# A change to a kernel

A Trainium2 kernel in raw Bass. Each change is traced through the code before it is run; then its result is given, and at the end why.

## The inputs

From the reference program:

~~~python
kernel_name = 'mk_macaron_d1_jaxref_r8_b0f5b7'
~~~

The reference program's inputs, by name, type and shape:

~~~text
L0_attn_x: float32 [16, 256, 128]
L0_attn_W_attn: float32 [128, 384]
L0_attn_b_attn: float32 [384]
L0_attn_W_proj: float32 [128, 128]
L0_attn_b_proj: float32 [128]
L0_ffn_Wg: float32 [16, 128]
L0_ffn_bg: float32 [16]
L0_ffn_Wgu: float32 [16, 128, 256]
L0_ffn_bgu: float32 [16, 256]
L0_ffn_Wd: float32 [16, 128, 128]
L0_ffn_bd: float32 [16, 128]
~~~

## The kernel

This version passes the check below. Parts that the changes do not touch are left out, as marked.

~~~python
from contextlib import ExitStack
import numpy as np
import concourse.bass as bass
from concourse import mybir
F32 = mybir.dt.float32
F32R = mybir.dt.float32r
BF16 = mybir.dt.bfloat16
I32 = mybir.dt.int32
U32 = mybir.dt.uint32
ALU = mybir.AluOpType
ACT = mybir.ActivationFunctionType
AX = mybir.AxisListType
P = 128
B, T, C = 16, 256, 128
N = B * T
NT = N // P
QUAD = 4
NQ = NT // QUAD
GROUPS = ((0, 1), (1, 2), (2, 4), (4, 8))
GROUPS_2 = tuple((q, q + 1) for q in range(NQ))
MERGED = NQ - 2
E, TOPK, F = 16, 2, 128
SIDES = 2
QSIDE = NQ // SIDES
TSIDE = NT // SIDES
REGION = N // SIDES + P
TILES = TSIDE * TOPK + E
TABW = 2 * TILES
LAST = C - 1
# ... lines 30 to 42 left out
QT = T // P
# ... lines 44 to 50 left out
ROUTED = {
# ... lines 52 to 56 left out
    "ranks": (24, 32, 40, 48, 52, 58),
# ... lines 58 to 68 left out
def shape_constants():
# ... lines 70 to 75 left out
    for g in range(SIDES):
# ... lines 77 to 85 left out
    for g in range(2):
        for part in range(MAXP):
            for half in range(2):
                k[half * HALF + part * 2 + g, K_SEL + g * P:K_SEL + (g + 1) * P] = 1
# ... lines 90 to 92 left out
        self.eng, self.sem, self.count, self.turns = eng, sem, 0, 0
# ... lines 94 to 106 left out
def build_block(nc, x, w_g, g_last, w_gu, up_last, w_d, b_d, attn_last, b_proj, w_attn, w_proj, konst, out):
    ctx = ExitStack()
    with ctx:
        def sb(name, shape, dt=F32):
            return ctx.enter_context(nc.sbuf_tensor(name, shape, dt))
        def sem(name):
            return ctx.enter_context(nc.semaphore(name))
        banks = ctx.enter_context(nc.psum_tensor("banks", [P, 8, 512], F32))
        bank = [banks[:, i, :] for i in range(8)]
        rows_dram = nc.dram_tensor("rows_by_expert", (P + SIDES * E * REGION, C), F32, kind="Internal").ap()
        stack_dram = [[nc.dram_tensor(f"{n}_by_part{i}", (P, PARTS, QUAD * P), BF16, kind="Internal").ap() for i in range(2)] for n in "qk"]
        results_dram = [nc.dram_tensor(f"results_by_tile{g}", (TILES * P, C), F32, kind="Internal").ap() for g in range(SIDES)]
        xs = sb("x_resident", [P, QT + NT, C])
        xr = xs[:, QT:, :]
# ... lines 121 to 129 left out
        bias_hi = sb("bias_hi", [1, C], BF16)
        bias_mid = sb("bias_mid", [1, C], BF16)
        bias_lo = sb("bias_lo", [1, C], BF16)
        bias3 = sb("bias3", [3, C], BF16)
# ... lines 134 to 138 left out
        mv = sb("mv", [P, NT, 2])
        veps = sb("veps", [P, NT])
        rstd = sb("rstd", [P, NT])
        neghalf = sb("neghalf", [P, NT])
        xnT = sb("xnT", [P, 2, QUAD * P])
        lg = sb("lg", [P, NQ, QUAD, E])
# ... lines 145 to 149 left out
        macc = sb("macc", [P, NQ + SIDES, E], BF16)
        msum = sb("msum", [P, NQ, E])
        gap = sb("gap", [P, NT])
        rank = sb("rank", [P, NQ, QUAD, E])
        rsel = sb("rsel", [P, NQ, QUAD * TOPK, E])
# ... lines 155 to 163 left out
        delta = sb("delta", [P, SIDES, E])
# ... lines 165 to 170 left out
        tab = sb("tab", [1, SIDES, TABW], I32)
# ... lines 172 to 189 left out
        shift = sb("shift", [P, NT])
# ... lines 191 to 214 left out
        def rows_of(f, q):
            at = NT * C + q * QUAD * C if f == 0 else SLOTS * QT * GRP * VW + 3 * GRP * P + q * QUAD * C
            if at + QUAD * C > NT * TOPK * C:
                return last_row
            return by_token[:, at:at + QUAD * C].rearrange("p (n c) -> p n c", c=C)
        def before(q):
            return q + q // QSIDE
# ... lines 222 to 235 left out
        def cum_bank(p):
            return bank[7][:, 0:2 * E] if p < SIDES else counts_bank(p)[:, P + E:P + 3 * E]
        def routed(n, step):
            return ROUTED[step].index(n) if n in ROUTED[step] else None
        def reads_until(n):
            return sum(at <= n for step in ("logits", "ranks") for at in ROUTED[step]) + 2 * (n >= TABLE_COUNTS) + (n >= TABLE_SUMS)
# ... lines 242 to 245 left out
        s_x = [sem(f"s_x{i}") for i in range(NQ)]
        s_bias3 = sem("s_bias3")
        s_setup = sem("s_setup")
# ... lines 249 to 252 left out
        s_rstd = sem("s_rstd")
        s_xn = sem("s_xn")
        s_xnTp = sem("s_xnTp")
        s_xnT = sem("s_xnT")
        s_logit = sem("s_logit")
        s_mask = sem("s_mask")
        s_rank = sem("s_rank")
        s_pos = sem("s_pos")
        s_scat = [sem(f"s_scat{g}") for g in range(SIDES)]
# ... lines 262 to 280 left out
        s_got = [sem(f"s_got{i}") for i in range(NQ)]
# ... lines 282 to 284 left out
        s_asetup = sem("s_asetup")
        s_read = sem("s_read")
        a_comb = sem("a_comb")
        a_half = sem("a_half")
        a_mid = sem("a_mid")
        a_got = sem("a_got")
        a_veps = sem("a_veps")
        a_rstd = sem("a_rstd")
# ... lines 293 to 298 stand in the diff
        a_high = [sem(f"a_{n}_high") for n in "qk"]
        a_rest = [sem(f"a_{n}_rest") for n in "qk"]
        a_low = [sem(f"a_{n}_low") for n in "qk"]
        a_spread = [sem(f"a_{n}_spread") for n in "qk"]
        a_v = sem("a_v")
        a_vs = sem("a_vs")
        a_s = sem("a_s")
        a_s_late = sem("a_s_late")
# ... lines 307 to 354 left out
        def _(sp):
            sp.dma_start(xr[:, 0:QUAD, :], x_t[:, 0:QUAD, :]).then_inc(s_x[0], 16)
            sp.dma_start(kc[:, 0:K_Z], konst[:, 0:K_Z]).then_inc(s_const, 16)
            for q in range(1, NQ):
                if q == 3:
                    sp.dma_start(kc[:, K_Z:], konst[:, K_Z:]).then_inc(s_masks, 16)
                sp.dma_start(xr[:, QUAD * q:QUAD * q + QUAD, :], x_t[:, QUAD * q:QUAD * q + QUAD, :]).then_inc(s_x[q], 16)
            sp.dma_start(bias_in[:, :], b_proj).then_inc(s_bias3, 16)
            w_of_expert = w_all.rearrange("p (e w) -> p e w", e=E)
            sp.dma_start(w_of_expert[:, :, 0:2 * F], w_gu.rearrange("p (e w) -> p e w", e=E)).then_inc(s_wexp, 16)
            sp.dma_start(gu_last[:, :], up_last.partition_broadcast(P)).then_inc(s_wexp, 16)
            sp.dma_start(w_in[:, :], w_attn).then_inc(s_watt, 16)
            sp.dma_start(w_in_last[:, :], attn_last.partition_broadcast(P)).then_inc(s_watt, 16)
            sp.dma_start(w_of_expert[:, :, 2 * F:EW], w_d.rearrange("p (e w) -> p e w", e=E)).then_inc(s_wexp, 16)
            sp.dma_start(w_of_expert[:, :, EW:WB], b_d.rearrange("e c -> (e c)").partition_broadcast(P).rearrange("p (e c) -> p e c", e=E)).then_inc(s_wexp, 16)
            sp.dma_start(w_out[:, :], w_proj).then_inc(s_watt, 16)
# ... lines 371 to 379 stand in the diff
                for k in range(2):
                    sp.dma_start(tab[0:1, g, k * TILES:(k + 1) * TILES], tabc[0:TILES, k:k + 1]).then_inc(s_tab, 16)
                sp.wait_ge(s_tab, 32 * (p + 1))
            def load(p, t, k, rows):
                beyond_first(sp, s_xTp, p * PAIRS + (t * DUOS + (k + 1 - DUOS)))
                for i in range(2):
                    u = 2 * k + i
                    sp.dma_start(xt[:, u, :], rows_dram[bass.ds(rows[k % 2 * 2 + i], P), :]).then_inc(s_xt[u], 16)
            def load_turn(p, t):
                for k in range(DUOS):
                    if k % 2 == 0:
                        rows = registers(nc, sp, tab[0:1, p % SIDES, bass.ds(t * UNROLL + (TILES + 2 * k), 4)], SIDES * E * REGION)
                    load(p, t, k, rows)
            def experts(p):
                if p == SIDES:
# ... lines 395 to 400 left out
            for f in range(2):
                first, second = 2 * f, 2 * f + 1
                if f == 1:
                    stack_rest(sp)
                table_of(first)
                if f == 0:
                    sp.wait_ge(s_zero, 16)
                sp.wait_ge(s_scat[0], 16 * TOPK * TSIDE * (f + 1))
                load_turn(first, 0)
# ... lines 410 to 415 stand in the diff
                load_turn(second, 0)
                experts(second)
                if f == 0:
                    stack_pair(sp, 0, 0)
            for q in range(NQ):
                sp.wait_ge(s_comb, q + 1)
                sp.dma_start(out_t[:, QUAD * q:QUAD * q + QUAD, :], xr[:, QUAD * q:QUAD * q + QUAD, :]).then_inc(s_out, 16)
            sp.wait_ge(s_out, 16 * NQ)
        @block.gpsimd
        def _(pool):
            nc.gpsimd.memset(zeros[:, :], 0.0).then_inc(s_pool, 1)
            nc.gpsimd.memset(neghalf[:, :], -0.5).then_inc(s_pool, 1)
            nc.gpsimd.memset(by_token.rearrange("p (n c) -> p n c", c=C)[:, NT:, LAST:C], 1.0)
# ... lines 429 to 436 left out
            def gather(q, to, done, those, paces=None):
                for j in those:
# ... lines 439 to 441 left out
                    pool.indirect_dma_start(
                        out=to[:, j, :], out_offset=None,
                        in_=results_dram[q // QSIDE], in_offset=bass.IndirectOffsetOnAxis(ap=tilepos[:, c:c + 1], axis=0)).then_inc(done, 16)
            def gather_pair(x, those, paces):
                if x % QSIDE == 0 and those[0] == 0:
                    stored(x // QSIDE)
# ... lines 448 to 451 left out
            def weigh(x):
                pool.wait_ge(a_got, (x + 1) * (16 * QUAD * TOPK))
                nc.gpsimd.tensor_tensor(yg_of_token, yg_of_token, wts[:, :, x * QUAD:(x + 1) * QUAD].rearrange("p k n -> p n k").unsqueeze(3).to_broadcast([P, QUAD, TOPK, C]),
                                        ALU.mult).then_inc(a_half, 1)
            def add_result(x, k):
                mine = xr[:, x * QUAD:(x + 1) * QUAD, :]
# ... lines 458 to 465 left out
            def root_of_pair(x):
                pool.wait_ge(a_veps, x + 1)
                nc.gpsimd.tensor_tensor(a_rs[:, :], a_ve[:, :], neghalf[:, 0:QUAD], ALU.pow).then_inc(a_rstd, 1)
                if x > 1:
                    pool.wait_ge(a_rstd, x + 1)
                    nc.gpsimd.tensor_tensor(a_shift[:, :], a_less[:, :], a_rs[:, :], ALU.mult).then_inc(a_moved, 1)
# ... lines 472 to 477 left out
            def root(f, group, lo, hi):
                pool.wait_ge(s_veps, f * len(GROUPS) + group + 1)
                ts = slice(lo * QUAD, hi * QUAD)
                nc.gpsimd.tensor_tensor(rstd[:, ts], veps[:, ts], neghalf[:, ts], ALU.pow).then_inc(s_rstd, 1)
                if f == 1 and lo < MERGED:
                    pool.wait_ge(s_rstd, len(GROUPS) + group + 1)
                    nc.gpsimd.tensor_tensor(shift[:, ts], less[:, ts], rstd[:, ts], ALU.mult).then_inc(s_moved, 1)
            def scatter(f, those, paces=None):
                for j in those:
                    q, c = j // (QUAD * TOPK), j
                    if j % (QUAD * TOPK) == 0:
                        pool.wait_ge(s_pos, f * NQ + q + 1)
                    if paces is not None:
                        pool.wait_ge(*paces[j - those[0]])
                    pool.indirect_dma_start(
                        out=rows_dram, out_offset=bass.IndirectOffsetOnAxis(ap=posi[:, c:c + 1], axis=0),
                        in_=rows_of(f, q)[:, j // TOPK % QUAD, :], in_offset=None).then_inc(s_scat[q // QSIDE], 16)
            def of_quads(lo, hi):
                return range(lo * QUAD * TOPK, hi * QUAD * TOPK)
            for f in range(2):
# ... lines 498 to 508 stand in the diff
                    nc.gpsimd.tensor_copy(identb[:, :], ident).then_inc(s_asetup, 1)
                    nc.gpsimd.tensor_copy(mask_k.rearrange("p h k -> p (h k)"), kc[:, K_MK:K_MK + 2 * P]).then_inc(s_asetup, 1)
                    nc.gpsimd.tensor_copy(select[:, :, :].rearrange("p a k -> p (a k)"), kc[:, K_SEL:K_SEL + 2 * P]).then_inc(s_asetup, 1)
                    pool.wait_ge(s_pool, 3)
                    nc.gpsimd.memset(vz_pairs[:, :, 0:3:2, D:2 * D], 1.0).then_inc(s_vz, 1)
                    every = range(QUAD * TOPK)
                    of_first = [(s_y, PAIRS + 2 + j) for j in every]
# ... lines 516 to 524 left out
                    def in_units(*units):
                        return [(a_max, min(low_parts_in(n), B * GRP)) for n in units]
                    for x in range(1, B // 2):
# ... lines 528 to 537 left out
                        else:
                            scatter(1, range(12, 13))
# ... lines 540 to 543 left out
                        else:
                            scatter(1, range(13, 14))
# ... lines 546 to 548 left out
                        elif later:
                            scatter(1, range(0, 3), in_units(u + 2, u + 2, u + 3))
# ... lines 551 to 557 left out
                        elif later:
                            scatter(1, range(3, 4), in_units(u + 4))
                            root(1, x - 2, *GROUPS_2[x - 2])
                            scatter(1, range(4, 12), in_units(u + 4, u + 5, u + 5, u + 6, u + 6, u + 6, u + 7, u + 7))
                        else:
                            scatter(1, range(14, 19), in_units(u + 2, u + 2, u + 3, u + 3, u + 4))
                            root(1, x - 2, *GROUPS_2[x - 2])
                            scatter(1, range(19, 26), in_units(u + 5, u + 5, u + 6, u + 6, u + 6, u + 7, u + 7))
                            u += UNITS // 2
                            scatter(1, range(26, 37), in_units(u, u, u, u + 1, u + 1, u + 2, u + 2, u + 2, u + 3, u + 3, u + 4))
                            root(1, MERGED, *GROUPS_2[MERGED])
                            scatter(1, range(37, 48), in_units(u + 5, u + 5) + [(a_pv, u + n) for n in (5, 5, 6, 6, 6, 7, 7, 7, 8)])
                else:
                    root(1, NQ - 1, *GROUPS_2[NQ - 1])
                    scatter(1, of_quads(6, 8))
                    for q in range(NQ):
                        if q % QSIDE == 0:
                            stored(SIDES + q // QSIDE)
                        paces = [(s_y, 3 * PAIRS + 4 + (q * QUAD * TOPK + j) * 2 // 3) for j in range(QUAD * TOPK)] if q < QSIDE else None
                        gather(q, last_results[:, q * QUAD * TOPK:(q + 1) * QUAD * TOPK, :], s_got[q], range(QUAD * TOPK), paces)
        def attention_scalar(act, normalise_rows, router):
            def evac_xT(x, at=7):
                act.wait_ge(a_Tp, x + 1)
                nc.scalar.activation(xaT[:, :], bank[at][:, :], ACT.Identity).then_inc(a_xT, 1)
            def high(which, x, at=7):
                act.wait_ge(a_made[which], x + 1)
                beyond_first(act, a_spread[which], x * 48)
                nc.scalar.activation(parts[which][:, 0, :], bank[at][:, :], ACT.Identity).then_inc(a_high[which], 1)
            def evac_v(x, half, at=7):
                act.wait_ge(a_v, x + 1)
                to = vz_pairs[:, half * 4 * QT * GRP:(half + 1) * 4 * QT * GRP, 0:3:2, 0:D]
                nc.scalar.activation(to, bank[at][:, :].rearrange("p (a j d) -> p a j d", j=2, d=D), ACT.Identity).then_inc(a_vs, 1)
            def evac_max(t, s):
# ... lines 591 to 593 left out
                nc.scalar.activation(mT[:, s % 2, :], bank[0][:, 0:QT * P], ACT.Identity, scale=-1.0).then_inc(a_mT, 1)
            def exp(t, s):
                n = t * UNITS + s
                act.wait_ge(a_st, n + 1)
                nc.scalar.activation(pT[:, s % 2, :],
                                     banks[:, 3:6, :].rearrange("p a q -> p (a q)"), ACT.Exp, scale=SCALE).then_inc(a_exp, 1)
            def evac_sums(b):
                act.wait_ge(a_pv, (b + 1) * GRP)
                act.wait_ge(a_ytok, b + 1)
                nc.scalar.activation(ysum[:, :], bank[6][:, :], ACT.Identity).then_inc(a_ysum, 1)
            def evac_y_channels(b):
                act.wait_ge(a_ych, b + 2)
                nc.scalar.activation(yT[:, :], bank[7][:, 0:QT * P], ACT.Identity).then_inc(a_yT, 1)
            def first_pair(p, t, k):
# ... lines 608 to 620 left out
            def unit(t, s):
# ... lines 622 to 635 left out
                if steps.normalise is not None:
                    normalise(steps.normalise)
# ... lines 638 to 641 left out
                router(t, s)
            def normalise(x):
                act.wait_ge(a_moved, x - 1)
                act.wait_ge(a_Tp, x)
                for i in range(QUAD):
                    last = nc.scalar.activation(xa[:, i, 0:LAST], xr[:, x * QUAD + i, 0:LAST], ACT.Identity, bias=a_shift[:, i:i + 1], scale=a_rs[:, i:i + 1])
                last.then_inc(a_xn, 1)
            def units():
# ... lines 650 to 653 left out
            return first_pair, units
        @block.scalar
        def _(act):
            act.dma_start(wg[:, :], w_g).then_inc(s_const, 16)
            act.dma_start(wg_last[:, :], g_last.partition_broadcast(P)).then_inc(s_const, 16)
            def evac_xn(f, q):
                act.wait_ge(s_xnTp, f * NQ + q + 1)
                if merged(f, q):
                    act.wait_ge(s_logit, f * NQ + q)
                elif q >= 2:
                    act.wait_ge(s_logit, f * NQ + q - 1)
                nc.scalar.activation(xnT_of(f, q), turn_bank(f, q), ACT.Identity).then_inc(s_xnT, 1)
            def normalise_rows(t, s):
                q = routed(t * UNITS + s, "rows")
                if q is not None:
                    act.wait_ge(s_moved, group_of(q) + 1)
                    for t in range(QUAD * q, QUAD * q + QUAD):
                        last = nc.scalar.activation(rows_of(1, q)[:, t - QUAD * q, 0:LAST], xr[:, t, 0:LAST], ACT.Identity, bias=shift[:, t:t + 1], scale=rstd[:, t:t + 1])
                    last.then_inc(s_xn, 1)
            def router(t, s):
                q = routed(t * UNITS + s, "rows")
                if q is not None:
                    evac_xn(1, q)
            for f in range(2):
                if f == 0:
                    first_pair, units = attention_scalar(act, normalise_rows, router)
                else:
                    units()
                def weigh_tokens():
                    act.wait_ge(s_mask, (f + 1) * NQ)
                    nc.scalar.activation(wts[:, 0, :], gap[:, :], ACT.Sigmoid).then_inc(s_wts, 1)
                    nc.scalar.activation(wts[:, 1, :], gap[:, :], ACT.Sigmoid, scale=-1.0).then_inc(s_wts, 1)
                def last_groups(p, t, k):
                    if p == SIDES:
                        at = t * DUOS + k
                        if at == 0:
# ... lines 690 to 698 stand in the diff
                    act.wait_ge(s_fixed, 4)
                held = {}
                def copy_weights(p, t, k):
                    if isinstance(t, int) and (t, k) == (0, 0):
                        act.wait_ge(s_tab, 32 * (p + 1))
                    key = (p, t if isinstance(t, int) else str(t), k // 2)
                    if key not in held:
                        held[key] = registers(nc, act, tab[0:1, p % SIDES, bass.ds(t * UNROLL + k // 2 * 4, 4)], (E - 1) * WB)
                    beyond_first(act, s_y, p * PAIRS + (t * DUOS + (k + 1 - DUOS)))
                    for i in range(2):
                        last = nc.scalar.activation(w_tile[:, 2 * k + i, :], w_all[:, bass.ds(held[key][k % 2 * 2 + i], EW)], ACT.Identity)
                    last.then_inc(s_w, 1)
                def evac_x(p, t, k):
                    act.wait_ge(s_xTp, p * PAIRS + (t * DUOS + (k + 1)))
                    nc.scalar.activation(xT[:, k % 2, :], bank[k % 2][:, 0:2 * P], ACT.Identity).then_inc(s_xT, 1)
                def sigmoid(p, t, k):
                    act.wait_ge(s_gu, p * PAIRS + (t * DUOS + (k + 1)))
                    nc.scalar.activation(sig[:, k % 2, :, :].rearrange("p n f -> p (n f)"), bank[2 + k % 2][:, 0:2 * P],
                                         ACT.Sigmoid, scale=ALPHA).then_inc(s_sig, 1)
                def store(p, t, k):
                    act.wait_ge(s_ysb[k], p * TURNS + (t + 1))
                    act.dma_start(results_t[p % SIDES][:, bass.ds(t * DUOS + k, 1), :, :], ysb[:, k:k + 1, :, :]).then_inc(s_store[k], 16)
# ... lines 721 to 727 stand in the diff
                ch.wait()
                ch.mark(nc.vector.memset(spare[:, :], 0.0))
            def stats(x):
                dve.wait_ge(a_comb, x + 1)
                ch.mark(nc.vector.memset(spare[:, :], 0.0))
                for i in range(QUAD):
                    ch.mark(nc.vector.bn_stats(a_st6[:, i, :], row(x, i)))
# ... lines 735 to 738 left out
                nc.vector.tensor_scalar(a_less[:, :], a_mv[:, :, 0], -1.0, None, ALU.mult)
                nc.vector.tensor_scalar(a_ve[:, :], a_mv[:, :, 1], EPS, None, ALU.add).then_inc(a_veps, 1)
            def normalise(x):
                dve.wait_ge(a_rstd, x + 1)
                beyond_first(dve, a_Tp, x)
                if isinstance(x, int) and x == 0:
                    nc.vector.memset(xa[:, :, LAST:C], 1.0)
                for i in range(QUAD):
                    last = nc.vector.tensor_scalar(xa[:, i, 0:LAST], row(x, i)[:, 0:LAST], a_mv[:, i, 0:1], a_rs[:, i:i + 1], ALU.subtract, ALU.mult)
                last.then_inc(a_xn, 1)
# ... lines 749 to 771 left out
            def divide(b):
# ... lines 773 to 776 left out
                nc.vector.tensor_tensor(yn.rearrange("p (a d) -> p a d", d=D), by_head[:, :, 0:D], rsum[:, :].unsqueeze(2).to_broadcast([P, QT * H, D]),
                                        ALU.mult).then_inc(a_yn, 1)
# ... lines 779 to 784 left out
                dve.wait_ge(a_rest[which], 1)
                ch.mark(nc.vector.tensor_copy(parts[which][:, 1, :], rest[which][:, :]))
                ch.wait()
                nc.vector.tensor_tensor(parts[which][:, 2, :], rest[which][:, :], parts[which][:, 1, :],
                                        ALU.subtract).then_inc(a_low[which], 1)
            def first_pair(p, t, k):
                if p == 0 and t == 0:
                    if k == 0:
# ... lines 793 to 798 stand in the diff
                    stats(0)
                if (t, k) == (TURNS - 2, 2):
                    normalise(0)
                if (t, k) == (TURNS - 1, 1):
                    parts_of_first(0)
                if (t, k) == (TURNS - 1, 2):
                    parts_of_first(1)
                if (t, k) == (TURNS, 0):
                    stats(1)
                if (t, k) == (TURNS, 1):
                    normalise(1)
            def unit(t, s):
# ... lines 811 to 814 left out
                router(t, s, True)
# ... lines 816 to 827 left out
                router(t, s, False)
            def units():
# ... lines 830 to 835 left out
            return first_pair, units
        @block.vector
        def _(dve):
            ch = Chain(dve, s_vec)
            def setup():
                dve.wait_ge(s_const, 48)
                nc.vector.tensor_copy(tri[:, :], kc[:, K_TRI:K_TRI + P]).then_inc(s_setup, 1)
                ch.mark(nc.vector.memset(ones[:, :], 1.0))
                nc.vector.tensor_tensor(wg[0:LAST, :], wg[0:LAST, :], wg_last[0:LAST, :], ALU.subtract).then_inc(s_setup, 1)
                ch.mark(nc.vector.tensor_copy(utri[:, :], kc[0:E, K_U:K_U + 2 * E]))
                ch.mark(nc.vector.memset(macc[:, :, :], 0.0))
            for f in range(2):
                def stats(q):
# ... lines 849 to 852 left out
                    for t in range(QUAD * q, QUAD * q + QUAD):
                        ch.mark(nc.vector.bn_stats(st6[:, t, :], xr[:, t, :]))
                    ch.wait()
                    for t in range(QUAD * q, QUAD * q + QUAD):
                        ch.mark(nc.vector.bn_aggr(mv[:, t, :], st6[:, t, :]))
                def variances(q0, q1):
                    ch.wait()
                    ts = slice(QUAD * q0, QUAD * q1)
                    if f == 1:
                        nc.vector.tensor_scalar(less[:, ts], mv[:, ts, 0], -1.0, None, ALU.mult)
                    nc.vector.tensor_scalar(veps[:, ts], mv[:, ts, 1], EPS, None, ALU.add).then_inc(s_veps, 1)
                def normalise(q):
                    if f == 1 and q == NQ - 1:
                        nc.vector.memset(last_row[:, :, LAST:C], 1.0)
                    dve.wait_ge(s_rstd, len(GROUPS) + group_of(q) + 1 if f == 1 else root_of(q) + 1)
                    for t in range(QUAD * q, QUAD * q + QUAD):
                        last = nc.vector.tensor_scalar(rows_of(f, q)[:, t - QUAD * q, 0:LAST], xr[:, t, 0:LAST], mv[:, t, 0:1], rstd[:, t:t + 1],
                                                       ALU.subtract, ALU.mult)
                    last.then_inc(s_xn, 1)
# ... lines 872 to 883 left out
                def read_logits(q):
                    dve.wait_ge(s_logit, f * NQ + q + 1)
                    read(q, "logits", nc.vector.tensor_copy(lg[:, q, :, :], logits_bank(f, q).rearrange("p (n e) -> p n e", n=QUAD)))
                def best(q):
                    ts = slice(QUAD * q, QUAD * q + QUAD)
# ... lines 889 to 894 left out
                    ch.mark(nc.vector.tensor_tensor(gap[:, ts], mx[:, ts, 0], mx[:, ts, 1], ALU.subtract))
                def choose(q):
                    ts = slice(QUAD * q, QUAD * q + QUAD)
                    ch.wait()
                    ch.mark(nc.vector.tensor_copy(mif[:, ts, :], mi[:, ts, 0:TOPK]))
                    ch.wait()
                    ch.mark(nc.vector.tensor_tensor(
                        oh[:, ts, :, :].rearrange("p n k e -> p (n k) e"),
                        kc[:, K_E:K_E + E].unsqueeze(1).to_broadcast([P, QUAD * TOPK, E]),
                        mif[:, ts, :].rearrange("p n k -> p (n k)").unsqueeze(2).to_broadcast([P, QUAD * TOPK, E]), ALU.is_equal))
                    ch.wait()
                    ch.mark(nc.vector.tensor_tensor(mask[:, ts, :], oh[:, ts, 0, :], oh[:, ts, 1, :], ALU.add))
                    ch.wait()
                    ch.mark(nc.vector.tensor_reduce(msum[:, q, :], mask[:, ts, :].rearrange("p n e -> p e n"), AX.X, ALU.add))
# ... lines 909 to 913 left out
                def read_ranks(q):
                    dve.wait_ge(s_rank, f * NQ + q + 1)
                    read(q, "ranks", nc.vector.tensor_tensor(rank[:, q, :, :], ranks_bank(f, q).rearrange("p (n e) -> p n e", n=QUAD),
                                                             kc[:, K_BASE + q // QSIDE * E:K_BASE + (q // QSIDE + 1) * E].unsqueeze(1).to_broadcast([P, QUAD, E]), ALU.add))
                def positions(q):
                    after_read(q, "ranks")
                    for k in range(TOPK):
                        ch.mark(nc.vector.tensor_tensor(
                            rsel[:, q, :, :].rearrange("p (n k) e -> p n k e", k=TOPK)[:, :, k, :],
                            oh[:, QUAD * q:QUAD * q + QUAD, k, :], rank[:, q, :, :], ALU.mult))
                    ch.wait()
                    cs = slice(QUAD * TOPK * q, QUAD * TOPK * (q + 1))
# ... lines 926 to 928 left out
                def split_biases():
                    dve.wait_ge(s_bias3, 16)
                    ch.mark(nc.vector.tensor_copy(bias_hi[:, :], bias_in[:, :]))
                    ch.wait()
                    ch.mark(nc.vector.tensor_tensor(bias_in[:, :], bias_in[:, :], bias_hi[:, :], ALU.subtract))
                    ch.wait()
                    ch.mark(nc.vector.tensor_copy(bias_mid[:, :], bias_in[:, :]))
                    ch.wait()
                    ch.mark(nc.vector.tensor_tensor(bias_in[:, :], bias_in[:, :], bias_mid[:, :], ALU.subtract))
                    ch.wait()
                    nc.vector.tensor_copy(bias_lo[:, :], bias_in[:, :]).then_inc(s_setup, 1)
                def router(t, s, reading):
                    n = t * UNITS + s
                    if reading:
# ... lines 943 to 946 left out
                        if routed(n, "ranks") is not None:
                            read_ranks(routed(n, "ranks"))
# ... lines 949 to 965 left out
                    if n == LAST_ROWS:
                        normalise(MERGED)
                def counted(p, what, ins):
                    if p == SIDES:
# ... lines 970 to 973 left out
                def after_counted(p, what):
                    if p == SIDES:
# ... lines 976 to 978 left out
                def table_counts(p):
                    base = K_BASE + p % SIDES * E
                    dve.wait_ge(s_count, p + 1)
                    counted(p, "tokens", nc.vector.tensor_tensor(delta[:, p % SIDES, :], counts_bank(p)[:, P:P + E], kc[:, base:base + E], ALU.add))
                    counted(p, "counts", nc.vector.tensor_scalar(cnt[:, :], counts_bank(p)[0:E, 0:P], 1.0 / P, (P - 1.0) / P - 0.5 + 0.5 / P, ALU.mult, ALU.add))
# ... lines 984 to 987 left out
                def table_rest(p):
# ... lines 989 to 991 left out
                    ch.mark(nc.vector.scalar_tensor_tensor(out=delta[:, p % SIDES, :], in0=cum[:, 0:E], scalar=float(P),
                                                           in1=delta[:, p % SIDES, :], op0=ALU.mult, op1=ALU.subtract))
# ... lines 994 to 996 left out
                    ch.mark(nc.vector.tensor_scalar(rowof[:, :], delta[:, p % SIDES, :], -1.0, kc[:, K_ROW128:K_ROW128 + 1], ALU.mult, ALU.add))
                    ch.wait()
                    ch.mark(nc.vector.tensor_tensor(tmp2[:, 0, :], hot[:, :], kc[:, K_EW:K_EW + E], ALU.mult))
                    ch.mark(nc.vector.tensor_tensor(tmp2[:, 1, :], hot[:, :], rowof[:, :], ALU.mult))
# ... lines 1001 to 1005 left out
                def table(p):
                    table_counts(p)
                    table_rest(p)
                def in_tiles(p):
                    g = p % SIDES
                    cs = slice(g * TSIDE * TOPK, (g + 1) * TSIDE * TOPK)
                    moved = rsel[:, g * QSIDE:(g + 1) * QSIDE, :, :].rearrange("p q a e -> p (q a) e")
                    ch.mark(nc.vector.tensor_tensor(moved, oh[:, g * TSIDE:(g + 1) * TSIDE, :, :].rearrange("p n k e -> p (n k) e"),
                                                    delta[:, g, :].unsqueeze(1).to_broadcast([P, TSIDE * TOPK, E]), ALU.mult))
                    ch.wait()
                    ch.mark(nc.vector.tensor_reduce(ofs[:, :], moved, AX.X, ALU.add))
                    ch.wait()
                    nc.vector.tensor_tensor(tilepos[:, cs], ofs[:, :], posf[:, cs], ALU.add).then_inc(s_tilepos, 1)
                def adjust(n):
                    w_of = w_all.rearrange("p (e w) -> p e w", e=E)[0:LAST, 4 * n:4 * n + 4, 0:2 * F]
                    dve.wait_ge(s_wexp, 64)
                    nc.vector.tensor_tensor(w_of, w_of, gu_last[0:LAST, n * 8 * F:(n + 1) * 8 * F].rearrange("p (e w) -> p e w", e=4),
                                            ALU.subtract).then_inc(s_fixed, 1)
# ... lines 1024 to 1059 stand in the diff
                    stats(NQ - 1)
                    variances(NQ - 1, NQ)
                def halve_weights():
                    dve.wait_ge(s_wts, 2 * (f + 1))
                    ch.mark(nc.vector.tensor_scalar(wts[:, :, :], wts[:, :, :], 0.5, None, ALU.mult))
                    ch.wait()
                if f == 0:
                    halve_weights()
                def gate(p, t, k):
# ... lines 1069 to 1071 left out
                    ch.mark(nc.vector.scalar_tensor_tensor(out=gated, in0=gu[:, 0:2 * P], scalar=LIMIT, in1=gated, op0=ALU.min, op1=ALU.mult))
                    ch.mark(nc.vector.tensor_scalar(ups, gu[:, 2 * P:4 * P], LIMIT, -LIMIT, ALU.min, ALU.max))
                    ch.wait()
                    nc.vector.scalar_tensor_tensor(out=gT[:, k, :], in0=ups, scalar=1.0, in1=gated, op0=ALU.add, op1=ALU.mult).then_inc(s_gated, 1)
                held = {}
                def evac_y(p, t, k):
# ... lines 1078 to 1080 left out
                    if key not in held:
                        held[key] = registers(nc, dve, tab[0:1, p % SIDES, bass.ds(t * UNROLL + k // 2 * 4, 4)], (E - 1) * WB)
# ... lines 1083 to 1088 left out
                def last_groups(p, t, k):
                    if p != SIDES:
# ... lines 1091 to 1095 left out
                    if at == 2:
                        normalise(MERGED + 1)
# ... lines 1098 to 1110 left out
                    if at == 13:
                        in_tiles(2)
                    if at == 15:
                        in_tiles(3)
                expert_passes(dve, f, (2, gate), (4, evac_y), chain=(ch, 2), hook=first_pair if f == 0 else last_groups)
# ... lines 1116 to 1118 left out
                for q in range(NQ):
                    dve.wait_ge(s_got[q], 16 * QUAD * TOPK)
                    for k in range(TOPK):
                        for t in range(q * QUAD, (q + 1) * QUAD):
                            ins = nc.vector.scalar_tensor_tensor(out=xr[:, t, :], in0=last_results[:, t * TOPK + k, :],
                                                                 scalar=wts[:, k, t:t + 1], in1=xr[:, t, :], op0=ALU.mult, op1=ALU.add)
# ... lines 1125 to 1129 left out
        def attention_tensor(pe, small_products, turn_rows):
# ... lines 1131 to 1147 left out
            def head(s, g):
                v, j = s // GRP, slot_of(s, g)
                r = j % 2 * HALF
                return slice(r, r + HALF), v // 2, 2 * g + j // 2, v % 2 * T
# ... lines 1152 to 1182 left out
            def weights(t, s, ahead):
# ... lines 1184 to 1189 left out
                def maxima(g):
                    r = slot_of(s, g) % 2 * HALF
                    return slice(r, r + HALF)
# ... lines 1193 to 1278 left out
            def project_out(b):
                pe.wait_ge(a_yT, b + 2)
                nc.tensor.matmul(bank[7][:, 0:QT * C].rearrange("p (n c) -> p n c", c=C), ones[0:3, :],
                                 bias3[0:3, :].unsqueeze(1).to_broadcast([3, QT, C]), start=True, stop=False)
# ... lines 1283 to 1287 left out
            def first_pair(p, t, k):
                if p != 1:
                    return
                if (t, k) == (TURNS - 2, 3):
                    pe.wait_ge(s_watt, 48)
                    pe.wait_ge(s_asetup, 6)
                    pe.wait_ge(s_bias3, 64)
# ... lines 1295 to 1315 left out
            def bank7_free(t, s):
                q = routed(t * UNITS + s, "rows")
                if q is not None:
                    pe.wait_ge(s_xnT, NQ + q + 1)
# ... lines 1320 to 1355 left out
            def units():
# ... lines 1357 to 1370 left out
            return first_pair, units
        @block.tensor
        def _(pe):
            pe.wait_ge(s_const, 48)
            pe.wait_ge(s_setup, 2)
            for f in range(2):
                def transposes(q):
                    pe.wait_ge(s_xn, f * NQ + q + 1)
                    if q >= 2:
                        pe.wait_ge(s_xnT, f * NQ + q - 1)
                    to = turn_bank(f, q)
                    for i in range(QUAD):
                        last = nc.tensor.transpose(to[:, i * P:(i + 1) * P], rows_of(f, q)[:, i, :], ident)
                    last.then_inc(s_xnTp, 1)
                def logits(q):
                    pe.wait_ge(s_xnT, f * NQ + q + 1)
                    if q >= 2:
                        pe.wait_ge(s_mask, f * NQ + q - 1)
# ... lines 1389 to 1391 left out
                    last.then_inc(s_logit, 1)
                def ranks(q):
                    pe.wait_ge(s_mask, f * NQ + q + 1)
                    if q >= 2:
                        pe.wait_ge(s_pos, f * NQ + q - 1)
                    o = ranks_bank(f, q)
                    nc.tensor.matmul(o, tri[:, :], mask[:, QUAD * q:QUAD * q + QUAD, :].rearrange("p n e -> p (n e)"), start=True, stop=False)
                    for i in range(QUAD - 1):
                        n = QUAD - 1 - i
                        nc.tensor.matmul(o[:, (i + 1) * E:].rearrange("p (n e) -> p n e", n=n), ones[:, :],
                                         mask[:, QUAD * q + i, :].unsqueeze(1).to_broadcast([P, n, E]), start=False, stop=False)
                    nc.tensor.matmul(o.rearrange("p (n e) -> p n e", n=QUAD), ones[:, :],
                                     macc[:, before(q), :].unsqueeze(1).to_broadcast([P, QUAD, E]), start=False, stop=True).then_inc(s_rank, 1)
                def small_products(n):
                    if routed(n, "logits") is not None:
                        logits(routed(n, "logits"))
                    if routed(n, "ranks") is not None:
                        ranks(routed(n, "ranks"))
# ... lines 1410 to 1413 left out
                def counts(p):
                    nc.tensor.matmul(counts_bank(p)[0:E, 0:P], macc[:, before(QSIDE * (p % SIDES + 1) - 1) + 1, :], ones[:, :], start=True, stop=True)
                    nc.tensor.matmul(counts_bank(p)[:, P:P + E], ones[:, :], macc[:, before(QSIDE * (p % SIDES + 1) - 1) + 1, :], start=True, stop=True).then_inc(s_count, 1)
                def sums(p):
                    pe.wait_ge(s_ntile, p + 1)
                    nc.tensor.matmul(cum_bank(p), ntile[:, :], utri[:, :], start=True, stop=True).then_inc(s_cum, 1)
                if f == 0:
                    first_pair, units = attention_tensor(pe, small_products, transposes)
                else:
                    units()
                def table(p):
                    counts(p)
                    sums(p)
                    pe.wait_ge(s_table, p + 1)
                if f == 0:
                    for q in range(NQ + 1):
                        if q < NQ:
                            transposes(q)
                            logits(q)
                        if q != 1:
                            ranks(max(q - 1, 0))
                        if q == QSIDE:
                            table(0)
                    table(1)
                def last_groups(p, t, k):
                    if p != SIDES:
                        return
                    at = t * DUOS + k
                    if at == 0:
                        transposes(MERGED)
                        logits(MERGED)
                    if at == 3:
                        ranks(MERGED)
                    if at == 4:
# ... lines 1448 to 1450 left out
                    if at == 7:
                        ranks(MERGED + 1)
# ... lines 1453 to 1482 left out
                expert_passes(pe, f, (1, turn_x), (2, gate_up), (4, down), hook=first_pair if f == 0 else last_groups)
class Steps:
    def __init__(self, t, s):
        v, j = s // GRP, s % GRP
        b = t * SLOTS + v
        last = isinstance(t, int) and t == TURNS_A - 1
# ... lines 1489 to 1496 left out
        self.divide = self.add = self.combine = self.normalise = None
# ... lines 1498 to 1504 left out
        else:
            if j == 0:
                self.v, self.normalise = pair(1), pair(2)
# ... lines 1508 to 1521 left out
def root_of(q):
    return next(group for group, (lo, hi) in enumerate(GROUPS) if lo <= q < hi)
def group_of(q):
    return next(group for group, (lo, hi) in enumerate(GROUPS_2) if lo <= q < hi)
def registers(nc, eng, table, most):
    return nc.values_load_multi_w_load_instructions(table, engines=[eng.engine], min_val=0, max_val=most,
                                                    skip_runtime_bounds_check_because="the table is made on the chip")[1]
# ... lines 1529 to 1531 left out
def expert_passes(eng, f, *steps, chain=None, hook=None):
    def slot(p, t, k):
        for behind, step in steps:
# ... lines 1535 to 1538 left out
            if isinstance(turn, int) and turn < 0:
                if p % SIDES:
# ... lines 1541 to 1548 left out
    for p in range(f * SIDES, (f + 1) * SIDES):
        peeled = 2 if p == 1 else 0
        if p == SIDES:
# ... lines 1552 to 1564 left out
    for k in range(max(behind for behind, _ in steps)):
        slot(f * SIDES + 1, TURNS, k)
_OUT = (B, T, C)
def kernel(**inputs):
# ... lines 1569 to 1575 left out
    parts = {
        "x": w["L0_attn_x"].reshape(N, C),
        "w_g": np.concatenate([w_g[:LAST], b_g]),
        "g_last": w_g[LAST],
        "w_gu": np.concatenate([w_gu[:LAST], b_gu]),
        "up_last": w_gu[LAST],
        "w_d": w["L0_ffn_Wd"].transpose(1, 0, 2).reshape(F, E * C),
        "b_d": w["L0_ffn_bd"],
        "w_attn": np.concatenate([w_attn[:LAST], b_attn]),
        "attn_last": w_attn[LAST],
# ... lines 1586 to 1598 left out
~~~

## The check

Each version is built for the chip and then run in the instruction-level simulator with its race detector on. The run must end, and the outputs must be finite and agree with the reference within bounds. A version can fail by a data race, a semaphore race, a deadlock, NaN or inf, wrong values, a read of memory that it has not written, or a refusal by the build. The simulator fills memory that was never written with NaN and refuses most reads of bytes that still belong to an earlier tile.

## Change 1, to the kernel above

~~~diff
--- before.py
+++ after.py
@@ -293,6 +293,7 @@
         a_xn = sem("a_xn")
         a_moved = sem("a_moved")
         s_moved = sem("s_moved")
+        s_shift = sem("s_shift")
         a_Tp = sem("a_Tp")
         a_xT = sem("a_xT")
         a_made = [sem(f"a_{n}_made") for n in "qk"]
@@ -371,9 +372,6 @@
             sp.wait_ge(s_pool, 1)
             sp.dma_start(rows_dram[0:SIDES * E * REGION, :].rearrange("(r w) c -> w r c", w=REGION)[0:P, :, :],
                          zeros[:, :].unsqueeze(1).to_broadcast([P, SIDES * E, C])).then_inc(s_zero, 16)
-            sp.wait_ge(s_setup, 3)
-            for r, part in enumerate((bias_hi, bias_mid, bias_lo)):
-                sp.dma_start(bias3[r:r + 1, :], part[:, :]).then_inc(s_bias3, 16)
             def table_of(p):
                 g = p % SIDES
                 sp.wait_ge(s_table, p + 1)
@@ -410,6 +408,10 @@
                 if f == 0:
                     table_of(second)
                 experts(first)
+                if f == 0:
+                    sp.wait_ge(s_setup, 3)
+                    for r, part in enumerate((bias_hi, bias_mid, bias_lo)):
+                        sp.dma_start(bias3[r:r + 1, :], part[:, :]).then_inc(s_bias3, 16)
                 if f == 1:
                     table_of(second)
                 sp.wait_ge(s_scat[1], 16 * TOPK * TSIDE * (f + 1))
@@ -498,11 +500,11 @@
                 if f == 0:
                     for group, (lo, hi) in enumerate(GROUPS[:-1]):
                         root(0, group, lo, hi)
-                    scatter(0, range(0, 3))
+                    scatter(0, range(0, 21))
                     root(0, len(GROUPS) - 1, *GROUPS[-1])
-                    by_router = [pace for q in range(1, NQ) for pace in [(s_logit, q + 1)] * 2 + [(s_rank, q + 1)] * 3]
+                    scatter(0, range(21, 37))
                     by_pairs = [pace for k in range(1, PAIRS) for pace in [(s_xTp, k)] + [(s_y, k - 3)] * (k in (5, 9, 13, 17))]
-                    scatter(0, range(3, 64), by_router + by_pairs[0:61 - len(by_router)])
+                    scatter(0, range(37, 64), by_pairs)
                     pool.wait_ge(s_fixed, 4)
                     nc.gpsimd.memset(vz[:, :, :], 0.0).then_inc(s_pool, 1)
                     pool.wait_ge(s_masks, 16)
@@ -690,9 +692,20 @@
                             evac_xn(1, MERGED)
                         if at == 4:
                             evac_xn(1, MERGED + 1)
+                def normalise(q):
+                    act.wait_ge(s_shift, root_of(q) + 1)
+                    for t in range(QUAD * q, QUAD * q + QUAD):
+                        last = nc.scalar.activation(rows_of(0, q)[:, t - QUAD * q, 0:LAST], xr[:, t, 0:LAST], ACT.Identity, bias=shift[:, t:t + 1], scale=rstd[:, t:t + 1])
+                    last.then_inc(s_xn, 1)
                 if f == 0:
-                    for q in range(NQ):
+                    evac_xn(0, 0)
+                    normalise(1)
+                    for q in range(1, NQ):
+                        if q + 1 < NQ and q != QSIDE - 1:
+                            normalise(q + 1)
                         evac_xn(0, q)
+                        if q == QSIDE - 1:
+                            normalise(q + 1)
                     weigh_tokens()
                 if f == 0:
                     act.wait_ge(s_wexp, 64)
@@ -721,7 +734,7 @@
                 expert_passes(act, f, (1, evac_x), (2, sigmoid), (0, copy_weights), (5, store), hook=first_pair if f == 0 else last_groups)
                 if f == 1:
                     weigh_tokens()
-        def attention_vector(dve, ch, router, in_tiles):
+        def attention_vector(dve, ch, router, prepare, in_tiles):
             def row(x, i):
                 return xr[:, bass.ds(x * QUAD + i, 1), :].rearrange("p a c -> p (a c)")
             def settle():
@@ -793,6 +806,8 @@
                         in_tiles(0)
                     if k == 2:
                         in_tiles(1)
+                if p == 0 and t == 1:
+                    prepare(k)
                 if p != 1:
                     return
                 if (t, k) == (TURNS - 2, 1):
@@ -1024,36 +1039,43 @@
                 def adjust_attention():
                     dve.wait_ge(s_watt, 48)
                     nc.vector.tensor_tensor(w_in[0:LAST, :], w_in[0:LAST, :], w_in_last[0:LAST, :], ALU.subtract).then_inc(s_asetup, 1)
+                def prepare(k):
+                    if k == 0:
+                        split_biases()
+                    if k == 2:
+                        adjust_attention()
                 if f == 0:
-                    first_pair, units = attention_vector(dve, ch, router, in_tiles)
+                    first_pair, units = attention_vector(dve, ch, router, prepare, in_tiles)
                     def spread_of(group):
                         for q in range(*GROUPS[group]):
                             stats(q)
                         variances(*GROUPS[group])
+                    def shift_of(group):
+                        lo, hi = GROUPS[group]
+                        ts = slice(QUAD * lo, QUAD * hi)
+                        dve.wait_ge(s_rstd, group + 1)
+                        nc.vector.scalar_tensor_tensor(out=shift[:, ts], in0=mv[:, ts, 0], scalar=-1.0, in1=rstd[:, ts],
+                                                       op0=ALU.mult, op1=ALU.mult).then_inc(s_shift, 1)
                     spread_of(0)
                     setup()
                     normalise(0)
+                    shift_of(0)
                     spread_of(1)
                     spread_of(2)
+                    shift_of(1)
+                    shift_of(2)
                     for q in range(NQ):
-                        if 0 < q < NQ - 1:
-                            normalise(q + 1)
                         read_logits(q)
                         top2(q)
-                        if q == 0:
-                            normalise(1)
-                        if q == 1:
-                            split_biases()
-                        if q == 2:
-                            adjust_attention()
-                        if 3 <= q < 7:
-                            adjust(q - 3)
+                        if q == QSIDE:
+                            shift_of(3)
                         read_ranks(q)
                         positions(q)
-                        if q == 0:
-                            spread_of(3)
                         if q == QSIDE - 1:
                             table(0)
+                            spread_of(3)
+                        if q >= QSIDE:
+                            adjust(q - QSIDE)
                     table(1)
                 else:
                     units()
~~~

### Trace

1. The hunks, in order.
- H1: new semaphore `s_shift`.
- H2, H3: SP's `wait_ge(s_setup, 3)` and the three `bias3` DMAs (`s_bias3`) move behind `experts(first)` for f = 0.
- H4: Pool's f = 0 scatters are split as 0..20, root 3, 21..36, 37..63; the `by_router` paces go. Touches `s_logit`, `s_rank` (paces dropped), `s_pos`, `s_veps`, `s_rstd`, `s_xTp`, `s_y`, `s_scat`.
- H5: new ScalarE `normalise(q)` for q = 1..7. It reads `xr`, `shift`, `rstd`, writes `rows_of(0, q)`, increments `s_xn`.
- H6, H7: `prepare(k)` is passed in and called at p = 0, t = 1.
- H8: VectorE gains `prepare` and `shift_of`, loses `normalise(1..7)`; `spread_of(3)` moves to q = 3 after `table(0)`; `adjust` moves to q = 4..7.

2. Constants. N = 4096, NT = 32, NQ = 8, QSIDE = 4, TSIDE = 16, TILES = 48. `QUAD * TOPK` = 8 scatters per quad. `root_of`: q = 0 gives 0, q = 1 gives 1, q = 2, 3 give 2, q = 4..7 give 3. `by_pairs` has PAIRS − 1 + 4 entries and `range(37, 64)` needs 27, so PAIRS ≥ 24; TILES / 2 = 24 fits. The definition of PAIRS is left out.

3. `shift` and `s_shift`. `shift_of(g)` waits `s_rstd >= g + 1`, reads `mv[:, ts, 0]` and `rstd[:, ts]`, writes `shift[:, ts]`. Is `mv` complete? `variances` opens with `ch.wait()` on the `bn_aggr` marks, ahead of `shift_of` on the same queue. ScalarE waits `s_shift >= root_of(q) + 1`: 2 for q = 1, 3 for q = 2, 3, and 4 for q = 4..7. All four increments come from VectorE in group order, so each value names the right group. Both tensor inputs are fp32 SBUF from partition 0, and the activation computes x·rstd − mean·rstd, the same value as subtract then mult.

4. `s_xn` now has two producers in f = 0. VectorE's `normalise(0)` gives 1; ScalarE gives 2..8. Can ScalarE's increment meet `pe.wait_ge(s_xn, 1)`? `normalise(1)` follows `evac_xn(0, 0)`, which waits `s_xnTp >= 1`, raised by `transposes(0)` after that very wait. The order is fixed by this chain.

5. ScalarE's order: evac0, n1, n2, evac1, n3, evac2, evac3, n4, n5, evac4, n6, evac5, n7, evac6, evac7. Does n4 block an evac that group 3 needs? It waits `s_shift >= 4`, from `shift_of(3)` at VectorE q = 4, and stands after evac3, so quads 0..3 are not held.

6. VectorE at q = 4. The loop reads:
`read_logits(q)`, `top2(q)`, `if q == QSIDE: shift_of(3)`.
So `shift_of(3)` comes after `read_logits(4)`, which holds `dve.wait_ge(s_logit, f * NQ + q + 1)` = 5. Who raises `s_logit` to 5? `logits(4)` on TensorE, which waits `s_xnT >= 5`. That comes from `evac_xn(0, 4)`, which waits `s_xnTp >= 5`, from `transposes(4)`, which waits `pe.wait_ge(s_xn, f * NQ + q + 1)` = 5.

7. Who raises `s_xn` to 5? Counting: VectorE n0 = 1, ScalarE n1 = 2, n2 = 3, n3 = 4, n4 = 5. n4 begins `act.wait_ge(s_shift, root_of(q) + 1)` with `root_of(4)` = 3, so 4. The increments of `s_shift` are `shift_of(0)`, `(1)`, `(2)` before the loop, giving 3, and `shift_of(3)` the fourth. The cycle would be: VectorE waits `s_logit >= 5`, TensorE waits `s_xn >= 5`, ScalarE waits `s_shift >= 4`, and the fourth increment sits behind VectorE's wait. Is there another increment of `s_xn`? VectorE's later `normalise` calls belong to f = 1 and to hooks past this loop; ScalarE's `normalise_rows` runs in `units()`, later on the blocked queue.

8. Does `read_logits(4)` really wait for 5 at this point, or does the count lag? `logits(q)` ends in `last.then_inc(s_logit, 1)`, called once per q in TensorE's loop `transposes(q)`, `logits(q)`. q = 0..3 give 4. `QSIDE = NQ // SIDES` = 8 // 2 = 4, so the test `q == QSIDE` fires in the trip whose first wait is for 5. The Trainium skill, page "PSUM — Partial Sum Buffer", states that the ScalarE and VectorE queues are strict FIFO, so `shift_of(3)` cannot pass `read_logits(4)` and its reader. `top2` is left out, but it stands after the wait and cannot release it. The cycle of step 7 holds on every schedule.

9. A second block, even earlier, at q = 3. VectorE runs `read_ranks(3)`, waiting `s_rank >= 4`. TensorE's loop issues `ranks(max(q - 1, 0))` when q ≠ 1: q = 0 gives ranks(0), q = 2 gives ranks(1), q = 3 gives ranks(2), q = 4 gives ranks(3), after `transposes(4)` and `logits(4)`. So `ranks(3)` stands behind `transposes(4)`, which waits `s_xn >= 5`. VectorE therefore stops at `read_ranks(3)`, before `table(0)` and `spread_of(3)`. The same lag appears at q = 1: `ranks(1)` needs `transposes(2)` and `logits(2)`, with `s_xn >= 3` from n2 and `s_mask >= 1`, both available. At q = 2, `ranks(2)` needs n3, available with `s_shift` = 3. At q = 3 it needs n4, which needs `shift_of(3)`, `root` 3 and `spread_of(3)`, all behind `read_ranks(3)`. This corrects step 6 on the place: VectorE halts one trip sooner, with `s_rank` = 3, `s_xn` = 4, `s_shift` = 3, `s_veps` = 3.

10. Pool up to the halt. Scatters 0..20 cover quads 0, 1, 2 and wait `s_pos >= 1, 2, 3`, which `positions(0..2)` supply. They read `rows_of(0, q)`, now written by ScalarE; the chain `s_xn`, `s_xnTp`, `s_xnT`, `s_logit`, `s_pos` orders that read. Then `root(0, 3, 4, 8)` waits `s_veps >= 4`, which never arrives. Dropping the paces removes no data wait from these scatters.

11. The remaining moves. SP's `bias3` DMAs wait `s_setup >= 3`, from `split_biases` at p = 0, t = 1, and TensorE waits `s_bias3 >= 64` only at p = 1. `adjust_attention` now adds to `s_asetup` later, against the wait for 6. `adjust(0..3)` at q = 4..7 feeds `s_fixed >= 4`. SP itself stops at `sp.wait_ge(s_table, 1)`. None of these is reached.

12. Weighing. Before the halt the new accesses are `shift_of(0..2)` and n1..n3, closed by `s_rstd`, `s_shift` and `ch.wait()`. One possible earlier report: n1..n3 read `rstd`, written on Pool and ordered through `shift_of`'s wait, and `xr`, ordered through `stats`; the first chain is complete as printed. The deadlock is certain on every schedule: VectorE at `s_rank >= 4`, TensorE at `s_xn >= 5`, ScalarE at `s_shift >= 4`, Pool at `s_veps >= 4`. The version is expected to fail by deadlock.

Verdict before the run: it deadlocks (chance of passing: 2 in 100).

### Result

The version deadlocked.

~~~text
DeadlockException: Deadlock detected!
simulate(): machine quiescent with 26 timeline(s) still parked — deadlock:
  core 0 I-1292: parked on SemWait { wait: SyncWait { sync_type: semaphore, id: 116, ant_name: Some("s_veps"), wait_mode: sem_ge_imm, wait_value: Some(4), wait_reg: None }, receive_overhead_ns: 35 }
  core 0 I-2424: parked on SemWait { wait: SyncWait { sync_type: semaphore, id: 181, ant_name: Some("s_shift"), wait_mode: sem_ge_imm, wait_value: Some(4), wait_reg: None }, receive_overhead_ns: 8 }
  core 0 I-4896: parked on SemWait { wait: SyncWait { sync_type: semaphore, id: 123, ant_name: Some("s_rank"), wait_mode: sem_ge_imm, wait_value: Some(4), wait_reg: None }, receive_overhead_ns: 7 }
[cut]
~~~

## Trying a fix

Step 9 found it: `s_rank` at 4 is VectorE's `read_ranks(3)`, `s_veps` at 4 is Pool's `root` 3, `s_shift` at 4 is ScalarE's `normalise(4)`. `spread_of(3)` must follow `positions(2)`, and `shift_of(3)` must precede `read_ranks(3)`; moving only one leaves a cycle.

~~~diff
--- before.py
+++ after.py
@@ -1068,11 +1068,12 @@
                         read_logits(q)
                         top2(q)
-                        if q == QSIDE:
+                        if q == QSIDE - 1:
                             shift_of(3)
                         read_ranks(q)
                         positions(q)
+                        if q == QSIDE - 2:
+                            spread_of(3)
                         if q == QSIDE - 1:
                             table(0)
-                            spread_of(3)
                         if q >= QSIDE:
                             adjust(q - QSIDE)
~~~

Scatters 0..20 need only `s_pos` 3, so `root` 3 runs after `positions(2)` and `spread_of(3)`; `shift_of(3)` then frees `normalise(4)`, `transposes(4)` and `ranks(3)`. The new places change no count. What remains is what the deadlock hid: whether turn 1 of pass 0 is peeled so that `prepare` is called, the later `bias3` DMAs, and 27 paces, which likely match 24 pairs. These weigh less than the closed chain. Chance of passing: 85 in 100.

The patched version passed the check.

The run confirms that the order breaks the cycle; it does not test either move alone, and the patched version was not run on a chip. The patch cures the fault. The try's "`spread_of(3)` must follow `positions(2)`" is false: it need only precede `shift_of(3)`, which must follow `positions(2)`. The patch gives up the change's place for `spread_of(3)` behind `table(0)`. Changing TensorE's lagged loop instead would take more: `ranks(3)` and TensorE's `table(0)` would both have to stand ahead of `transposes(4)`, since VectorE's `table(0)` waits on `s_count` before `spread_of(3)`, and `shift_of(3)` would have to move ahead of `read_logits(4)`.

## Why change 1 failed

The rule comes from the code: work that releases another engine must not stand behind a wait that can be met only after that release. Here the lag of `ranks(max(q - 1, 0))` in TensorE's loop decides where `spread_of(3)` and `shift_of(3)` may stand.

The original kernel had the same TensorE loop. It was protected because `spread_of(3)` ran at q = 0 and VectorE's `normalise(q + 1)` came before `read_logits(q)` for q = 1..6.

A chip would hang too: the Trainium skill, page "Debugging Trainium Hangs", names unsatisfiable semaphore waits as a cause of hangs.

The trace in hindsight. Step 9 decided it. Steps 6 to 8 found a second cycle, `shift_of(3)` behind `read_logits(4)`; it is real by the code but never reached, and the patched version no longer has it.

Step 5 is false in "quads 0..3 are not held": their evacuations pass, but `ranks(3)` stands behind `transposes(4)`, which needs `normalise(4)`, so the ranks and positions of quad 3 are held. Step 3 is false in "the same value": x·rstd − mean·rstd equals (x − mean)·rstd only up to rounding. Step 10 is false for quad 0 in "now written by ScalarE": scatters 0..7 read rows that VectorE's `normalise(0)` wrote. Neither bears on the deadlock.

Steps resting on left-out lines include step 2 (PAIRS), step 3 (`Chain`), step 7 (that `normalise_rows` runs in `units()`), step 9 (the `s_mask` increment), step 10 (the `s_pos` increment), step 11 (that `prepare` is reached at t = 1) and step 12 (the order of `xr` through `stats`). The patched version's pass settles step 12's doubt in the simulator: no race on `rstd` or `xr` was reported, and the moves that step 11 lists passed as well.

To carry over. When a step moves to another engine or later in a pipelined loop, follow each new wait back through every engine's program order, including loops the diff leaves alone. A producer that lags one trip, as `ranks(q - 1)` behind `transposes(q)`, can close a cycle.
